# A change to a kernel

A Trainium2 kernel in raw Bass for eight cores. Each change is traced through the code before it is run; then its result is given, and at the end why.

## The inputs

The reference program's inputs, by name, type and shape, before any split over the cores:

~~~text
x: float32 [4, 128, 1024]
ctx_2048: float32 [4, 2048, 1024]
mask_BxSxS2_ff0: float32 [4, 128, 2048]
L0_xattn_Wq: float32 [1024, 1024]
L0_xattn_bq: float32 [1024]
L0_xattn_Wk: float32 [1024, 1024]
L0_xattn_bk: float32 [1024]
L0_xattn_Wv: float32 [1024, 1024]
L0_xattn_bv: float32 [1024]
L0_attn_Wq: float32 [1024, 1024]
L0_attn_Wk: float32 [1024, 1024]
L0_attn_Wv: float32 [1024, 1024]
L0_attn_Wo: float32 [1024, 1024]
L0_attn_rms_w: float32 [1024]
L0_ffn_w_gate: float32 [4096, 1024]
L0_ffn_w_up: float32 [4096, 1024]
L0_ffn_w_down: float32 [1024, 4096]
L0_ffn_ln_weight: float32 [4096]
~~~

## The kernel

This version passes the check below. Parts that the changes do not touch are left out, as marked.

~~~python
import math
from contextlib import ExitStack
import numpy as np
import concourse.bass as bass
from concourse import mybir
ALU = mybir.AluOpType
ACT = mybir.ActivationFunctionType
F32 = mybir.dt.float32
BF16 = mybir.dt.bfloat16
FP8 = mybir.dt.float8e4
I16 = mybir.dt.int16
AX = mybir.AxisListType
CORES = 8
NB = 4
P = 128
OWN = NB * P // CORES
E = 1024
EB = E // P
# ... lines 19 to 21 left out
BT = 512 // P
# ... lines 23 to 26 left out
NH = 16
HD = E // NH
KIB = 1024
# ... lines 30 to 33 left out
ULK = 3 * EB + VT
ULQ, ULV, UWO = ULK + 8, ULK + 16, ULK + 24
UNITS = ULK + 32
LOADS = [*UC[0:2], *UQ, *UC[2:4], *UK[0:4], *UC[4:8], *UK[4:8], *UC[8:12], *UV[0:4], *UC[12:], *UV[4:8], *range(ULK, UNITS)]
R, RL = 8, 4
# ... lines 39 to 48 left out
SLOT, TURN, LAST = ring_slots()
# ... lines 50 to 59 left out
ROUNDED = {"exp": 2, "keys": (4, 5, 6, 8), "merged": 12, "maximum": 15, "context": NG, "values": UP + 10,
           "decay": UP + 9, "scores": UP + 15, "norm": UP + 15, "output": DOWN,
           "hidden": DOWN + 3}
TERNARY = {"keys": (3, 4, 5, 7), "merged": 9, "maximum": 12, "context": NG, "values": UP + 8,
           "decay": UP + 8, "scores": UP + 10, "output": DOWN, "exp": 2, "hidden": DOWN + 2}
# ... lines 65 to 72 left out
def dma_order():
    before = list(zip(GATE_BEFORE + UP_BEFORE + DOWN_BEFORE, FFN_ORDER))
    order = []
    for n in range(UNITS + 1):
        order += [("f", f) for b, f in before if b == n]
        order += [("a", k) for k in LOADS[n:n + 1]]
    return order
ORDER = dma_order()
MASK_AFTER = (UC[3], UC[3], UC[7], UC[11])
def rounds_on_act(r):
# ... lines 83 to 89 stand in the diff
        def at(name, kib, shape, dt):
            return nc.alloc_sbuf_tensor_at(name, shape, dt, offset=base + int(kib * KIB))
        def f_room(f):
# ... lines 93 to 98 left out
        raw = [at(f"ffn_raw{f}", f_room(f), [P, 2048], F32) for f in range(NF)]
        w16 = [at(f"w16_{f}", f_room(f), [P, 2, 2048], I16)[:, :, 0:1024] for f in range(NF)]
        tern = [at(f"tern{f}", f_room(f - f % NG + f % NG // 4) + (2, 6, 0, 4)[f % 4], [P, 2, 1024], FP8) for f in range(DOWN)]
        tern += [at(f"tern{f}", f_room(f), [P, 2, 2048], BF16)[:, :, 0:1024] for f in range(DOWN, NF)]
        ring = [at(f"ring{s}", 128 + 4 * s, [P, 1024], F32) for s in range(R)]
        keysT = at("keysT", 188, [P, EB, 512], F32)
        x = at("x", 160, [P, E], F32)
        xT = at("xT", 164, [P, EB, P], F32)
        vnew = at("vnew", 32, [P, E], F32)
        stage = at("stage", 172, [P, E], F32)
        ktok = at("ktok", 172, [P, E], F32)
        qT = at("qT", 176, [P, EB, P], F32)
        pT = at("pT", 180, [P, BT, P], F32)
        junk = at("junk", 186, [P, 2048], FP8)
# ... lines 113 to 130 stand in the diff
        xqT = at("xqT", 184, [P, EB, OWN], BF16)
        hq16 = at("hq16", 24, [P, IH], I16)
        hqb = at("hqb", 28, [P, IH], BF16)
        hqT = at("hqT", 160, [P, IH // P, P], BF16)
        at_small = [204 * KIB]
# ... lines 136 to 149 stand in the diff
        stats = small("stats", [P, 2, 6])
        mv = small("mv", [P, 2])
        vpe = small("vpe", [P, 1])
        rstd = small("rstd", [P, 5])
        kmax = small("kmax", [P, KB])
        negmax = small("negmax", [P, KB])
        rsum = small("rsum", [P, KB])
        alpha = small("alpha", [P, KB])
# ... lines 158 to 163 stand in the diff
        wscale = small("wscale", [P, 3])
        amax = small("amax", [P, 2])
        s127 = small("s127", [P, 2])
        isx = small("isx", [P, 1])
        scg = small("scg", [P, 1])
        scu = small("scu", [P, 1])
        hss = small("hss", [P, IC])
        hmax = small("hmax", [P, IC])
        hst = small("hst", [P, 2])
        hsum = small("hsum", [P, 1])
        hsc = small("hsc", [P, 1])
        yscale = small("yscale", [P, 1])
        assert base + at_small[0] <= nc.sbuf_usable_end, (base + at_small[0], nc.sbuf_usable_end)
        ps = es.enter_context(nc.psum_tensor("ps", [P, 8, 512], F32))
        def pair(b, rows=P):
            return ps[0:rows, b:b + 2, :].rearrange("p b c -> p (b c)")
        def sem(name):
            return es.enter_context(nc.semaphore(name))
        x_landed = sem("x_landed")
        ident_landed = sem("ident_landed")
# ... lines 184 to 186 left out
        rot_landed = sem("rot_landed")
# ... lines 188 to 190 left out
        ring_landed = [sem(f"ring_landed{s}") for s in range(R)]
        ffn_landed = [sem(f"ffn_landed{s}") for s in range(NG)]
        out_landed = sem("out_landed")
# ... lines 194 to 199 stand in the diff
        unit_used = sem("unit_used")
        tx_done = sem("tx_done")
        tq_done = sem("tq_done")
# ... lines 203 to 206 left out
        own_done = sem("own_done")
# ... lines 208 to 227 left out
        exp_done = sem("exp_done")
        alpha_done = sem("alpha_done")
        pT_ready = sem("pT_ready")
# ... lines 231 to 237 stand in the diff
        lqT_done = sem("lqT_done")
        v_act, v_dve = sem("v_act"), sem("v_dve")
        a_evac = sem("a_evac")
# ... lines 241 to 248 stand in the diff
        abs_act, abs_dve = sem("abs_act"), sem("abs_dve")
        tot_ready = sem("tot_ready")
        scales = sem("scales")
# ... lines 252 to 263 left out
        y_done = sem("y_done")
        def wait_unit(eng, k):
            eng.wait_ge(ring_landed[SLOT[k]], 16 * TURN[k])
# ... lines 267 to 272 left out
        def _(sp):
            sp.dma_start(x[:], x_in).then_inc(x_landed, 16)
            sp.dma_start(ident[:], ident_in).then_inc(ident_landed, 16)
            def source(k):
                for first, units in enumerate((UQ, UK, UV)):
                    if k in units:
                        return wx[EB * first + units.index(k)]
                return ctx[UC.index(k)] if k < ULK else wl[k - ULK]
            for kind, n in ORDER:
                if kind == "a":
                    if LAST[n] is not None:
                        sp.wait_ge(unit_used, LAST[n] + 1)
                    sp.dma_start(ring[SLOT[n]][:], source(n)).then_inc(ring_landed[SLOT[n]], 16)
                else:
                    m, u = divmod(n, NG)
                    if m == 1 and u < 2:
                        sp.wait_ge(scores_done, KB)
                    elif m == 1 and u < FIRST_UP + 1:
                        sp.wait_ge(pv_done, 1)
                    elif m == 1:
                        sp.wait_ge(ternary, u + 1)
                    elif m == 2 and u < OVER_UP:
                        sp.wait_ge(ternary, UP + FIRST_UP + u + 1)
                    elif m == 2 and u < OVER_UP + 2:
                        sp.wait_ge(unit_used, UNITS)
                    elif m == 2:
                        sp.wait_ge(gate_done, u - OVER_UP - 1)
                    sp.dma_start(raw[n][:], wf[n]).then_inc(ffn_landed[n % NG], 16)
                if (kind, n) == ("a", UQ[-1]):
                    sp.dma_start(bias[:], bqk).then_inc(bias_landed, 16)
                for b, mark in enumerate(MASK_AFTER):
                    if (kind, n) == ("a", mark):
                        if b >= 2:
                            sp.wait_ge(pt_done, b - 1)
                        sp.dma_start(sc[:, b % 2, :], mask[:, 512 * b:512 * b + 512]).then_inc(mask_landed[b % 2], 16)
                if (kind, n) == ("a", UV[-1]):
# ... lines 309 to 322 stand in the diff
            nc.gpsimd.memset(ones[:], 1.0).then_inc(consts_made, 1)
# ... lines 324 to 333 stand in the diff
                    pool.wait_ge(rstd_ready, n)
                nc.gpsimd.tensor_scalar(vpe[:], v, scale, eps, ALU.mult, ALU.add).then_inc(pchain, 1)
                pool.wait_ge(pchain, n + 2)
                nc.gpsimd.tensor_tensor(rstd[:, n:n + 1], vpe[:], mhalf[:], ALU.pow).then_inc(rstd_ready, 1)
        @block.scalar
        def _(act):
            done = {"abs": 0, "round": 0, "sums": 0}
# ... lines 341 to 345 left out
            def sum_abs(upto):
                for f in FFN_ORDER[done["abs"]:upto]:
                    if sums_on_act(f):
                        wait_ffn(act, f)
                        done["sums"] += 1
                        junk_free(abs_act, done["sums"])
                        nc.scalar.activation(junk[:], raw[f][:], ACT.Abs, accum_out=absacc[:, f:f + 1],
                                             saturate=False).then_inc(abs_act, 1)
                done["abs"] = max(done["abs"], upto)
            def round_weights(upto):
                for r in range(done["round"], upto):
# ... lines 357 to 360 left out
                    nc.scalar.activation(w16[r], raw[r][:].rearrange("p (h c) -> p h c", h=2), ACT.Copy, scale=wscale[:, m:m + 1]).then_inc(round_act, 1)
                done["round"] = max(done["round"], upto)
            def take_tokens(n):
                act.wait_ge(tx_done, 2 * n + 1)
                nc.scalar.copy(xT[:, 0:4, :].rearrange("p c t -> p (c t)"), ps[:, 4, :]).then_inc(xT_act, 1)
            def take_keys(t, b=4):
                cols = slice(t % BT * P, t % BT * P + P)
                act.wait_ge(keys_transposed, 2 * t + 1)
                if t < VT:
                    ins = nc.scalar.copy(keysT[:, 0:4, cols], ps[:, b, :].rearrange("p (c t) -> p c t", c=4))
                else:
                    for c in range(4):
                        ins = nc.scalar.activation(keysT[:, c, cols], ps[:, 4, c * P:(c + 1) * P], ACT.Identity,
                                                   bias=bias[:, EB + c:EB + c + 1])
# ... lines 375 to 378 left out
            act.wait_ge(unit_used, UQ[-1] + 1)
            nc.scalar.copy(stage[:, 0:512], ps[:, 2, :]).then_inc(q_act, 1)
# ... lines 381 to 387 left out
            for b in range(KB):
# ... lines 389 to 392 left out
                nc.scalar.activation(sc[:, b % 2, :], sc[:, b % 2, :], ACT.Exp, bias=negmax[:, b:b + 1],
                                     accum_out=rsum[:, b:b + 1]).then_inc(exp_done, 1)
                if b:
                    nc.scalar.activation(alpha[:, b:b + 1], kmax[:, b - 1:b], ACT.Exp, bias=negmax[:, b:b + 1]).then_inc(alpha_done, 1)
                if b == 1:
                    act.wait_ge(unit_used, UK[-1] + 1)
                    nc.scalar.copy(ktok[:, 0:512], ps[:, 0, :]).then_inc(k_act, 1)
# ... lines 400 to 406 left out
                        take_keys(BT * (b + 1) + j)
                        if b == MEAN_BLOCK:
                            round_weights(ROUNDED["keys"][j])
# ... lines 410 to 416 stand in the diff
            act.wait_ge(ltk_done, 1)
# ... lines 418 to 438 stand in the diff
            round_weights(ROUNDED["output"])
            sum_abs(SUMMED["output"])
            for ic in range(IC):
# ... lines 442 to 452 stand in the diff
                if ic >= 2:
                    act.wait_ge(hw_done, ic - 1)
                    act.wait_ge(hsq_done, ic - 1)
                act.wait_ge(gate_done, ic + 1)
                nc.scalar.activation(hid[:, ic % 2, :], ps[:, ic, :], ACT.Silu, scale=scg[:]).then_inc(silu_done, 1)
# ... lines 458 to 460 left out
                nc.scalar.activation(junk[:, 0:512], hid[:, ic % 2, :], ACT.Square,
                                     accum_out=hss[:, ic:ic + 1], saturate=False).then_inc(hsq_done, 1)
            round_weights(ROUNDED["hidden"])
            for m in (0, 2):
                cols = slice(512 * m, 512 * m + 512)
                act.wait_ge(hscale_done, 1)
                nc.scalar.activation(hq16[:, cols], hw[:, cols], ACT.Copy, scale=hsc[:]).then_inc(hq16_act, 1)
            act.wait_ge(thq_done, 1)
            nc.scalar.copy(hqT[:, 0:8, :].rearrange("p c t -> p (c t)"), ps[:, 3, :].bitcast(BF16)).then_inc(hqT_act, 1)
# ... lines 470 to 472 left out
        def _(dve):
            count = [0]
            done = {"abs": 0, "round": 0}
            def link(ins):
                count[0] += 1
                ins.then_inc(chain, 1)
                dve.wait_ge(chain, count[0])
            def sum_abs(upto):
                for f in FFN_ORDER[done["abs"]:upto]:
                    if not sums_on_act(f):
                        wait_ffn(dve, f)
                        nc.vector.tensor_reduce(absacc[:, f:f + 1], raw[f][:], AX.X, ALU.add,
                                                apply_absolute_value=True).then_inc(abs_dve, 1)
                done["abs"] = max(done["abs"], upto)
            def mean_sum(m):
# ... lines 488 to 491 left out
                nc.vector.tensor_reduce(tot[:, m:m + 1], absacc[:, NG * m:NG * m + NG], AX.X, ALU.add).then_inc(tot_ready, 1)
# ... lines 493 to 503 left out
            def make_ternary(upto):
                for r in range(done["round"], upto):
                    m, n = divmod(r, NG)
                    scale = wscale[:, m:m + 1]
# ... lines 508 to 518 left out
            def layer_stats(src):
                for h in range(2):
                    ins = nc.vector.bn_stats(stats[:, h, :], src[:, 512 * h:512 * h + 512])
                link(ins)
                nc.vector.bn_aggr(mv[:], stats[:].rearrange("p h s -> p (h s)")).then_inc(var_ready, 1)
# ... lines 524 to 526 left out
            def take_tokens(n):
                dve.wait_ge(tx_done, 2 * n + 2)
                nc.vector.tensor_copy(xT[:, 4:8, :].rearrange("p c t -> p (c t)"), ps[:, 5, :]).then_inc(xT_dve, 1)
            dve.wait_ge(x_landed, 16)
            layer_stats(x)
            dve.wait_ge(ident_landed, 16)
            nc.vector.tensor_copy(identb[:], ident[:]).then_inc(consts_made, 1)
            normalise(stage[:], x[:], 0).then_inc(normed, 1)
            take_tokens(0)
            def take_keys(t, b=4):
                cols = slice(t % BT * P, t % BT * P + P)
# ... lines 538 to 547 left out
            dve.wait_ge(unit_used, UQ[-1] + 1)
            nc.vector.tensor_copy(stage[:, 512:E], ps[:, 3, :]).then_inc(q_dve, 1)
# ... lines 550 to 556 left out
            for b in range(KB):
# ... lines 558 to 567 left out
                nc.vector.tensor_scalar(negmax[:, b:b + 1], kmax[:, b:b + 1], -1.0, None, ALU.mult).then_inc(max_done, 1)
                if b == 1:
                    dve.wait_ge(unit_used, UK[-1] + 1)
                    nc.vector.tensor_copy(ktok[:, 512:E], ps[:, 1, :]).then_inc(k_dve, 1)
# ... lines 572 to 574 left out
                if b == KB - 1:
                    make_ternary(TERNARY["maximum"])
                    dve.wait_ge(bv_landed, 16)
                    dve.wait_ge(unit_used, UV[-1] + 1)
                    for h in range(2):
                        half = slice(512 * h, 512 * h + 512)
                        nc.vector.tensor_tensor(vnew[:, half], ps[:, h, :], vnew[:, half], ALU.add).then_inc(vnew_done, 1)
                dve.wait_ge(pt_done, b + 1)
                nc.vector.tensor_copy(pT[:].rearrange("p c t -> p (c t)"), ps[:, 7, :]).then_inc(pT_ready, 1)
                if b < KB - 1:
# ... lines 585 to 588 left out
                    dve.wait_ge(unit_used, UC[BT * b + BT - 1] + 1)
                    if b:
                        dve.wait_ge(alpha_done, b)
                        dve.wait_ge(merged, b)
                        nc.vector.scalar_tensor_tensor(octx[:], octx[:], alpha[:, b:b + 1], pair(2), ALU.mult, ALU.add).then_inc(merged, 1)
                    else:
                        nc.vector.tensor_copy(octx[:], pair(2)).then_inc(merged, 1)
# ... lines 596 to 599 left out
            for b in range(1, KB):
                before = rsum[:, 0:1] if b == 1 else den[:, b - 1:b]
                link(nc.vector.scalar_tensor_tensor(den[:, b:b + 1], before, alpha[:, b:b + 1], rsum[:, b:b + 1], ALU.mult, ALU.add))
            link(nc.vector.reciprocal(rinv[:, 0:1], den[:, KB - 1:KB]))
            link(nc.vector.tensor_tensor(rinv[:, 1:2], rinv[:, 0:1], alpha[:, KB - 1:KB], ALU.mult))
            dve.wait_ge(merged, KB - 1)
            link(nc.vector.scalar_tensor_tensor(x[:], octx[:], rinv[:, 1:2], x[:], ALU.mult, ALU.add))
            make_ternary(TERNARY["context"])
            dve.wait_ge(pv_done, 1)
            for h in range(2):
                cols = slice(512 * h, 512 * h + 512)
                nc.vector.scalar_tensor_tensor(x[:, cols], ps[:, 2 + h, :], rinv[:, 0:1], x[:, cols],
                                               ALU.mult, ALU.add).then_inc(x_added, 1)
            dve.wait_ge(x_added, 2)
# ... lines 614 to 643 stand in the diff
            dve.wait_ge(unit_used, UWO)
            nc.vector.tensor_copy(vtok[:, 512:E], ps[:, 1, :]).then_inc(v_dve, 1)
            make_ternary(TERNARY["decay"])
            dve.wait_ge(decay_landed, 16)
            for par in range(2):
                dve.wait_ge(a_done, par + 1)
# ... lines 650 to 679 stand in the diff
            dve.wait_ge(lnb_done, IC)
            sum_abs(SUMMED["products"])
            def hidden(ic):
                cols = slice(512 * ic, 512 * ic + 512)
                dve.wait_ge(up_done, ic + 1)
                dve.wait_ge(silu_done, ic + 1)
                nc.vector.scalar_tensor_tensor(hid[:, ic % 2, :], ps[:, 4 + ic, :], scu[:], hid[:, ic % 2, :],
                                               ALU.mult, ALU.mult).then_inc(hid_done, 1)
# ... lines 688 to 690 left out
                nc.vector.tensor_tensor(hw[:, cols], hid[:, ic % 2, :], lnb[:, cols], ALU.mult).then_inc(hw_done, 1)
                dve.wait_ge(hw_done, ic + 1)
                return nc.vector.tensor_reduce(hmax[:, ic:ic + 1], hw[:, cols], AX.X, ALU.max, apply_absolute_value=True)
# ... lines 694 to 698 left out
            link(ins)
            nc.vector.tensor_reduce(hst[:, 1:2], hmax[:], AX.X, ALU.max)
            dve.wait_ge(hsq_done, IC)
            nc.vector.tensor_reduce(hst[:, 0:1], hss[:], AX.X, ALU.add).then_inc(hst_ready, 1)
            dve.wait_ge(swap_done, 1)
            dve.wait_ge(hst_ready, 1)
            nc.vector.tensor_tensor(hsum[:], hst[:, 0:1], ps[:, 1, 0:1], ALU.add).then_inc(var_ready, 1)
            link(nc.vector.tensor_tensor(amax[:, 1:2], hst[:, 1:2], ps[:, 1, 1:2], ALU.max))
            round_ahead(ROUNDED_ON_DVE[2][0])
            dve.wait_ge(rstd_ready, 5)
            link(nc.vector.tensor_scalar(amax[:, 1:2], amax[:, 1:2], rstd[:, 4:5], 1e-5, ALU.mult, ALU.max))
            link(nc.vector.reciprocal(s127[:, 1:2], amax[:, 1:2]))
            nc.vector.scalar_tensor_tensor(hsc[:], s127[:, 1:2], 127.0, rstd[:, 4:5], ALU.mult, ALU.mult).then_inc(hscale_done, 1)
            dve.wait_ge(hscale_done, 1)
            for m in (1, 3):
                cols = slice(512 * m, 512 * m + 512)
                nc.vector.tensor_scalar(hq16[:, cols], hw[:, cols], hsc[:], 127.0, ALU.mult, ALU.min).then_inc(hq16_dve, 1)
            for m in range(4):
                cols = slice(512 * m, 512 * m + 512)
# ... lines 718 to 721 left out
                nc.vector.tensor_scalar(hqb[:, cols], hq16[:, cols], -128.0, 127.0, ALU.max, ALU.min).then_inc(hq_done, 1)
            make_ternary(TERNARY["hidden"])
            dve.wait_ge(thq_done, 2)
# ... lines 725 to 733 stand in the diff
                pe.wait_ge(normed, n + 1)
                for c in range(EB):
                    ins = nc.tensor.transpose(ps[:, 4 + c // 4, (c % 4) * P:(c % 4 + 1) * P],
                                              stage[:, c * P:(c + 1) * P], ident[:])
# ... lines 738 to 741 left out
            def project(units, b, chunks, lhs):
                for c in chunks:
                    wait_unit(pe, units[c])
                    for h in range(2):
# ... lines 746 to 751 stand in the diff
                    if c % 4 == 3:
                        ins.then_inc(done, 1)
            def transpose_keys(t, b=4):
# ... lines 755 to 762 left out
                transpose_features(ring[SLOT[UC[t]]] if t < VT else ktok, b, keys_transposed)
            def scores(b):
                pe.wait_ge(keysT_act, BT * (b + 1))
                pe.wait_ge(keysT_dve, BT * (b + 1))
                for c in range(EB):
                    ins = nc.tensor.matmul(ps[:, 6, :], qT[:, c, :], keysT[:, c, :], start=(c == 0), stop=(c == EB - 1))
                ins.then_inc(scores_done, 1)
            def block_values(b):
                pe.wait_ge(exp_done, b + 1)
                for c in range(BT):
                    ins = nc.tensor.transpose(ps[:, 7, c * P:(c + 1) * P], sc[:, b % 2, c * P:(c + 1) * P], ident[:])
                ins.then_inc(pt_done, 1)
                for c in range(BT):
# ... lines 776 to 784 left out
                    values = ring[SLOT[UC[t]]] if t < VT else vnew
# ... lines 786 to 788 left out
                    if t < VT:
                        ins.then_inc(unit_used, 1)
# ... lines 791 to 795 left out
            pe.wait_ge(ident_landed, 16)
# ... lines 797 to 799 left out
            project(UQ, 2, range(EB), xT)
# ... lines 801 to 809 left out
            for b, (units, chunks) in enumerate(((UK, range(0, 4)), (UK, range(4, 8)), (UV, range(0, 4)), (UV, range(4, 8)))):
# ... lines 811 to 813 left out
                if units is UV and chunks[0] == 0:
                    pe.wait_ge(k_act, 1)
                    pe.wait_ge(k_dve, 1)
                project(units, 0, chunks, xT)
                if b == MEAN_BLOCK:
                    pe.wait_ge(scales, 1)
# ... lines 820 to 841 stand in the diff
            pe.wait_ge(lqT_done, 1)
            pe.wait_ge(scales, 2)
            for par in range(2):
                rows = slice(HD * par, HD * par + HD)
                for hp in range(NH // 2):
                    ins = nc.tensor.matmul(ps[:, (5, 2)[par], hp * OWN:(hp + 1) * OWN], lkT[rows, hp, :], lqT[rows, hp, :],
                                           start=True, stop=True)
                ins.then_inc(a_done, 1)
# ... lines 850 to 880 stand in the diff
                for c in range(EB):
                    f = first + 4 * ic + c // 2
                    pe.wait_ge(ternary, f + 1)
                    for t in range(2):
                        ins = nc.tensor.matmul(ps[OWN * t:OWN * t + OWN, b + ic, :], xqT[:, c, :],
                                               tern[f][:, c % 2, 512 * t:512 * t + 512], start=(c == 0), stop=(c == EB - 1))
                ins.then_inc(done, 1)
            pe.wait_ge(lnb_done, IC)
            for ic in range(IC):
# ... lines 890 to 896 stand in the diff
                pe.wait_ge(hq_done, 2 * m + 2)
                for c in range(8):
                    j = 8 * m + c
                    ins = nc.tensor.transpose(ps[:, 3 + m, :].bitcast(BF16)[:, c * P:(c + 1) * P], hqb[:, j * P:(j + 1) * P], identb[:])
# ... lines 901 to 903 left out
            for ib in range(I // P):
# ... lines 905 to 907 left out
                for h in range(2):
                    ins = nc.tensor.matmul(ps[OWN * h:OWN * h + OWN, 2, :], hqT[:, j, OWN * t:OWN * t + OWN], tern[f][:, ib % 2, 512 * h:512 * h + 512],
                                           start=(ib == 0), stop=(ib == I // P - 1))
            ins.then_inc(down_done, 1)
def _constants(half):
    own = np.arange(OWN * half, OWN * half + OWN)
    order = np.concatenate([own, np.arange(OWN * (1 - half), OWN * (1 - half) + OWN)])
    freq = (1.0 / 1024.0) ** np.linspace(0.0, 1.0, HD // 4, dtype=np.float32)
    freq = np.concatenate([freq.astype(np.float32), np.zeros(HD // 4, np.float32)])
    theta = order.astype(np.float32)[:, None] * freq[None, :]
# ... lines 918 to 923 stand in the diff
    diff = own[None, :] - order[:, None]
# ... lines 925 to 931 stand in the diff
        for ic in range(IC):
            rows[t, ic, ic, t] = 1.0
    return rows.reshape(2 * IC, IC * P)
def kernel(**inputs):
    import concourse.bacc as _bacc
    from concourse.bass_utils import run_bass_kernel_spmd as _run
    a = {k: np.asarray(v) for k, v in inputs.items()}
    ctx = a["ctx_2048"]
    def rows(w_io):
        return w_io.reshape(EB, P, E)
    def hidden_units(w):
        return w.reshape(2, IC, 512, EB // 2, 2, P).transpose(1, 3, 5, 4, 0, 2).reshape(NG, P, 2048)
    down = a["L0_ffn_w_down"].T.reshape(NG, 2, P, E).transpose(0, 2, 1, 3).reshape(NG, P, 2048)
    shared = {
        "wx": np.concatenate([rows(a[f"L0_xattn_W{n}"].T) for n in "qkv"]),
        "bqk": np.concatenate([a[f"L0_xattn_b{n}"].reshape(EB, P) for n in "qk"]).T,
        "bv": a["L0_xattn_bv"],
        "wl": np.concatenate([rows(a[f"L0_attn_W{n}"]) for n in "kqvo"]),
        "wf": np.concatenate([hidden_units(a["L0_ffn_w_gate"]), hidden_units(a["L0_ffn_w_up"]), down]),
        "lnw_in": np.stack([a["L0_ffn_ln_weight"].reshape(2 * IC, 512), _spread()], axis=1),
        "rmsw": a["L0_attn_rms_w"].reshape(EB, P).T,
        "ident_in": np.eye(P, dtype=np.float32),
# ... lines 954 to 973 stand in the diff
        maps.append({k: one[k] if k in one else shared[k] for k in names})
    nc = _bacc.Bacc("TRN2", target_bir_lowering=False, num_devices=CORES)
    args = [nc.dram_tensor(k, maps[0][k].shape, F32, kind="ExternalInput").ap() for k in names]
    out = nc.dram_tensor("out", (OWN, E), F32, kind="ExternalOutput").ap()
    build(nc, *args, out)
    r = _run(nc, maps, core_ids=list(range(CORES)))
    return np.stack([np.concatenate([r.results[2 * b]["out"], r.results[2 * b + 1]["out"]]) for b in range(NB)])
~~~

## The check

Each version is built for the chip and then run in the instruction-level simulator with its race detector on. The run must end, and the outputs must be finite and agree with the reference within bounds. A version can fail by a data race, a semaphore race, a deadlock, NaN or inf, wrong values, a read of memory that it has not written, or a refusal by the build. The simulator fills memory that was never written with NaN and refuses most reads of bytes that still belong to an earlier tile.

## Change 1, to the kernel above

~~~diff
--- before.py
+++ after.py
@@ -83,7 +83,7 @@
     return r % NG not in ROUNDED_ON_DVE[r // NG]
 def sums_on_act(f):
     return f % NG not in SUMMED_ON_DVE[f // NG]
-def build(nc, x_in, mask, ctx, wx, bqk, bv, wl, wf, lnw_in, rmsw, rot_cos, rot_sin, decay, ident_in, swap_in, out):
+def build(nc, x_in, mask, ctx, wx, bqk, bv, wl, wf, lnw_in, rmsw, rot_in, decay, ident_in, swap_in, out):
     es = ExitStack()
     with es:
         base = (nc.sbuf_base + 31) // 32 * 32
@@ -113,18 +113,18 @@
         octx = at("octx", 168, [P, E], F32)
         sc = at("sc", 182, [P, 2, 512], F32)
         rot1 = at("rot1", 180, [P, E], F32)
-        otok = at("otok", 164, [P, E], F32)
+        otok = at("otok", 164, [P, E // 2], F32)
         asb = at("asb", 160, [P, 2, 512], F32)
-        xd = at("xd", 168, [P, E], F32)
+        xd = at("xd", 168, [P, E // 2], F32)
         rot2 = at("rot2", 172, [P, E], F32)
-        oT = at("oT", 172, [P, EB, P], F32)
+        oT = at("oT", 172, [P, EB, OWN], F32)
         lkT = at("lkT", 176, [P, EB, P], F32)
         vtok = at("vtok", 180, [P, E], F32)
         lqT = at("lqT", 184, [P, EB, OWN], F32)
-        xn3 = at("xn3", 160, [P, E], F32)
+        xn3 = at("xn3", 160, [P, E // 2], F32)
         hw = at("hw", 160, [P, IH], F32)
-        xq16 = at("xq16", 172, [P, E], I16)
-        xqb = at("xqb", 174, [P, E], BF16)
+        xq16 = at("xq16", 172, [P, E // 2], I16)
+        xqb = at("xqb", 174, [P, E // 2], BF16)
         hid = at("hid", 172, [P, 2, 512], F32)
         lnw = at("lnw", 164, [2 * IC, 2, 512], F32)
         lnb = at("lnb", 176, [P, IH], F32)
@@ -136,14 +136,13 @@
         def small(name, shape, dt=F32):
             n = int(np.prod(shape[1:])) * (2 if dt in (BF16, I16) else 4)
             t = at(name, at_small[0] / KIB, shape, dt)
-            at_small[0] += (n + 31) // 32 * 32
+            at_small[0] += (n + 7) // 8 * 8
             return t
         ident = small("ident", [P, P])
         swap = small("swap", [P, P])
         identb = small("identb", [P, P], BF16)
         ones = small("ones", [P, P])
-        cosT = small("cosT", [P, HD])
-        sinT = small("sinT", [P, HD])
+        rot = small("rot", [P, 4, HD])
         bias = small("bias", [P, 2 * EB])
         wrms = small("wrms", [P, EB])
         mhalf = small("mhalf", [P, 1])
@@ -158,6 +157,7 @@
         den = small("den", [P, KB])
         rinv = small("rinv", [P, 2])
         ssq = small("ssq", [P, 1])
+        ssum = small("ssum", [P, 1])
         absacc = small("absacc", [P, NF])
         tot = small("tot", [P, 3])
         wmean = small("wmean", [P, 3])
@@ -194,6 +194,10 @@
         consts_made = sem("consts_made")
         var_ready = sem("var_ready")
         ssq_ready = sem("ssq_ready")
+        ssum_ready = sem("ssum_ready")
+        xstats_ready = sem("xstats_ready")
+        xmax_ready = sem("xmax_ready")
+        xswap_done = sem("xswap_done")
         rstd_ready = sem("rstd_ready")
         chain = sem("chain")
         pchain = sem("pchain")
@@ -231,7 +235,7 @@
         merged = sem("merged")
         vnew_done = sem("vnew_done")
         x_added = sem("x_added")
-        xd_act, xd_dve = sem("xd_act"), sem("xd_dve")
+        xd_act = sem("xd_act")
         krot_done = sem("krot_done")
         qrot_done = sem("qrot_done")
         lkT_act, lkT_dve = sem("lkT_act"), sem("lkT_dve")
@@ -241,8 +245,6 @@
         o_act, o_dve = sem("o_act"), sem("o_dve")
         oT_act, oT_dve = sem("oT_act"), sem("oT_dve")
         xscale_done = sem("xscale_done")
-        xd_kept = sem("xd_kept")
-        xq16_done = sem("xq16_done")
         xq_done = sem("xq_done")
         xqT_done = sem("xqT_done")
         lnb_done = sem("lnb_done")
@@ -309,14 +311,13 @@
                     sp.wait_ge(ternary, FIRST_UP + 1)
                     sp.dma_start(vnew[:], bv.partition_broadcast(P)).then_inc(bv_landed, 16)
                 if (kind, n) == ("a", UC[8]):
-                    sp.dma_start(cosT[:], rot_cos).then_inc(rot_landed, 16)
-                    sp.dma_start(sinT[:], rot_sin).then_inc(rot_landed, 16)
+                    sp.dma_start(rot[:].rearrange("p k d -> p (k d)"), rot_in).then_inc(rot_landed, 16)
                     sp.dma_start(swap[:], swap_in).then_inc(ident_landed, 16)
                     sp.dma_start(wrms[:], rmsw).then_inc(wrms_landed, 16)
             sp.wait_ge(y_done, 1)
             for h in range(2):
                 sp.dma_start(out[:, 512 * h:512 * h + 512],
-                             xd[OWN * h:OWN * h + OWN, 0:512]).then_inc(out_landed, 16)
+                             xd[OWN * h:OWN * h + OWN, :]).then_inc(out_landed, 16)
             sp.wait_ge(out_landed, 32)
         @block.gpsimd
         def _(pool):
@@ -324,10 +325,10 @@
             nc.gpsimd.memset(mhalf[:], -0.5).then_inc(pchain, 1)
             pool.wait_ge(pchain, 1)
             for n, (v, scale, eps) in enumerate([(mv[:, 1:2], 1.0, 1e-5), (mv[:, 1:2], 1.0, 1e-5),
-                                                 (ssq[:], 1.0 / E, 1e-5), (mv[:, 1:2], 1.0, 1e-5),
+                                                 (ssum[:], 1.0 / E, 1e-5), (mv[:, 1:2], 1.0, 1e-5),
                                                  (hsum[:], 1.0 / I, 1e-6)]):
                 if n == 2:
-                    pool.wait_ge(ssq_ready, 1)
+                    pool.wait_ge(ssum_ready, 1)
                 else:
                     pool.wait_ge(var_ready, n + 1 if n < 2 else n)
                 if n:
@@ -410,7 +411,7 @@
             round_weights(ROUNDED["context"])
             take_tokens(1)
             act.wait_ge(own_done, 1)
-            nc.scalar.copy(xd[:, 0:512], ps[:, 6, :]).then_inc(xd_act, 1)
+            nc.scalar.copy(xd[:], ps[:, 6, :]).then_inc(xd_act, 1)
             round_weights(NG)
             act.dma_start(asb[:], decay).then_inc(decay_landed, 16)
             sum_abs(DOWN)
@@ -418,21 +419,24 @@
             nc.scalar.copy(lkT[:, 0:4, :].rearrange("p c t -> p (c t)"), ps[:, 6, :]).then_inc(lkT_act, 1)
             round_weights(ROUNDED["values"])
             act.wait_ge(ltq_done, 1)
-            nc.scalar.copy(lqT[:].rearrange("p c t -> p (c t)"), ps[:, 4, :]).then_inc(lqT_done, 1)
+            nc.scalar.copy(lqT[:].rearrange("p (h j) t -> p j h t", h=2), ps[:, 4, :].rearrange("p (j h t) -> p j h t", j=4, h=2)).then_inc(lqT_done, 1)
             act.wait_ge(unit_used, UWO)
             nc.scalar.copy(vtok[:, 0:512], ps[:, 0, :]).then_inc(v_act, 1)
             round_weights(ROUNDED["scores"])
             act.wait_ge(o_done, 1)
-            nc.scalar.copy(otok[:, 0:512], ps[:, 6, :]).then_inc(o_act, 1)
+            nc.scalar.copy(otok[:, 0:256], ps[:, 6, 0:256]).then_inc(o_act, 1)
             junk_free(ssq_ready, 1)
+            act.wait_ge(o_act, 1)
             act.wait_ge(o_dve, 1)
-            nc.scalar.activation(junk[:, 0:E], pair(6), ACT.Square, accum_out=ssq[:],
+            nc.scalar.activation(junk[:, 0:512], otok[:], ACT.Square, accum_out=ssq[:],
                                  saturate=False).then_inc(ssq_ready, 1)
             round_weights(ROUNDED["norm"])
             act.wait_ge(to_done, 1)
             act.wait_ge(wrms_landed, 16)
-            for c in range(4):
-                ins = nc.scalar.activation(oT[:, c, :], ps[:, 4, c * P:(c + 1) * P], ACT.Copy, scale=wrms[:, c:c + 1])
+            for j in range(2):
+                for h in range(2):
+                    c = 4 * h + j
+                    ins = nc.scalar.activation(oT[:, c, :], ps[:, 4, j * P + h * OWN:j * P + h * OWN + OWN], ACT.Copy, scale=wrms[:, c:c + 1])
             ins.then_inc(oT_act, 1)
             act.wait_ge(to_done, 2)
             act.dma_start(lnw[:], lnw_in).then_inc(lnw_landed, 16)
@@ -442,11 +446,9 @@
                 act.wait_ge(spread_done, ic + 1)
                 nc.scalar.copy(lnb[:, 512 * ic:512 * ic + 512], ps[:, 4 + ic, :]).then_inc(lnb_done, 1)
             sum_abs(SUMMED["residual"])
-            act.wait_ge(xscale_done, 1)
-            nc.scalar.activation(xq16[:, 0:512], xn3[:, 0:512], ACT.Copy, scale=s127[:, 0:1]).then_inc(xq16_done, 1)
             act.wait_ge(txq_done, 1)
-            nc.scalar.copy(xqT[:].rearrange("p c t -> p (c t)"), ps[:, 2, 0:256].bitcast(BF16)).then_inc(xqT_done, 1)
-            nc.scalar.copy(xd[OWN:P, 0:512], xd[OWN:P, 512:E]).then_inc(xd_kept, 1)
+            nc.scalar.copy(xqT[:].rearrange("p (h j) t -> p j h t", h=2),
+                           ps[:, 2, 0:256].bitcast(BF16).rearrange("p (j h t) -> p j h t", j=4, h=2)).then_inc(xqT_done, 1)
             sum_abs(SUMMED["tokens"])
             act.wait_ge(scg_ready, 1)
             for ic in range(IC):
@@ -614,30 +616,27 @@
             layer_stats(x)
             normalise(stage[:], x[:], 1).then_inc(normed, 1)
             take_tokens(1)
-            dve.wait_ge(own_done, 1)
-            nc.vector.tensor_copy(xd[:, 512:E], ps[:, 7, :]).then_inc(xd_dve, 1)
-            def rotate(dst, b, rows):
-                heads = "p (h d) -> p h d"
+            def rotate(dst, src, k, heads):
+                cols = slice(0, heads * HD)
+                whole = "p (h d) -> p h d"
                 halves = "p (h s d) -> p h s d"
-                table = [rows, NH, HD]
-                src = pair(b, rows)
-                nc.vector.tensor_tensor(rot1[0:rows].rearrange(heads, h=NH), src.rearrange(heads, h=NH),
-                                        cosT[0:rows].unsqueeze(1).broadcast_to(table), ALU.mult)
+                nc.vector.tensor_tensor(rot1[:, cols].rearrange(whole, h=heads), src.rearrange(whole, h=heads),
+                                        rot[:, k, :].unsqueeze(1).broadcast_to([P, heads, HD]), ALU.mult)
                 for s in range(2):
                     d = slice(32 * s, 32 * s + 32)
-                    ins = nc.vector.tensor_tensor(dst[0:rows].rearrange(halves, h=NH, s=2)[:, :, s, :],
-                                                  src.rearrange(halves, h=NH, s=2)[:, :, 1 - s, :],
-                                                  sinT[0:rows, d].unsqueeze(1).broadcast_to([rows, NH, 32]), ALU.mult)
+                    ins = nc.vector.tensor_tensor(dst[:, cols].rearrange(halves, h=heads, s=2)[:, :, s, :],
+                                                  src.rearrange(halves, h=heads, s=2)[:, :, 1 - s, :],
+                                                  rot[:, k + 1, d].unsqueeze(1).broadcast_to([P, heads, 32]), ALU.mult)
                 link(ins)
-                return nc.vector.tensor_tensor(dst[0:rows], dst[0:rows], rot1[0:rows], ALU.add)
+                return nc.vector.tensor_tensor(dst[:, cols], dst[:, cols], rot1[:, cols], ALU.add)
             make_ternary(NG)
-            dve.wait_ge(rot_landed, 32)
+            dve.wait_ge(rot_landed, 16)
             dve.wait_ge(unit_used, ULQ)
-            rotate(rot2, 0, P).then_inc(krot_done, 1)
+            rotate(rot2, pair(0), 0, NH).then_inc(krot_done, 1)
             dve.wait_ge(ltk_done, 2)
             nc.vector.tensor_copy(lkT[:, 4:8, :].rearrange("p c t -> p (c t)"), ps[:, 7, :]).then_inc(lkT_dve, 1)
             dve.wait_ge(unit_used, ULV)
-            rotate(rot2, 2, OWN).then_inc(qrot_done, 1)
+            rotate(rot2, ps[:, 2, :], 2, NH // 2).then_inc(qrot_done, 1)
             mean_sum(1)
             mean_take(1)
             make_ternary(TERNARY["values"])
@@ -650,30 +649,41 @@
                 nc.vector.tensor_tensor(asb[:, par, :], ps[:, (5, 2)[par], :], asb[:, par, :], ALU.mult).then_inc(a_evac, 1)
             make_ternary(TERNARY["scores"])
             dve.wait_ge(o_done, 1)
-            nc.vector.tensor_copy(otok[:, 512:E], ps[:, 7, :]).then_inc(o_dve, 1)
+            nc.vector.tensor_copy(otok[:, 256:512], ps[:, 7, 0:256]).then_inc(o_dve, 1)
             dve.wait_ge(to_done, 2)
             dve.wait_ge(wrms_landed, 16)
-            for c in range(4, EB):
-                ins = nc.vector.tensor_scalar(oT[:, c, :], ps[:, 3, (c - 4) * P:(c - 3) * P], wrms[:, c:c + 1], None, ALU.mult)
+            for j in range(2, 4):
+                for h in range(2):
+                    c = 4 * h + j
+                    ins = nc.vector.tensor_scalar(oT[:, c, :], ps[:, 3, (j - 2) * P + h * OWN:(j - 2) * P + h * OWN + OWN],
+                                                  wrms[:, c:c + 1], None, ALU.mult)
             ins.then_inc(oT_dve, 1)
+            dve.wait_ge(ssq_ready, 1)
+            dve.wait_ge(xswap_done, 1)
+            nc.vector.tensor_tensor(ssum[:], ssq[:], ps[:, 7, 0:1], ALU.add).then_inc(ssum_ready, 1)
             make_ternary(TERNARY["output"])
             sum_abs(SUMMED["output"])
             dve.wait_ge(unit_used, UNITS)
             dve.wait_ge(rstd_ready, 3)
-            link(nc.vector.scalar_tensor_tensor(xd[:], pair(0), rstd[:, 2:3], xd[:], ALU.mult, ALU.add))
-            layer_stats(xd)
+            dve.wait_ge(xd_act, 1)
+            link(nc.vector.scalar_tensor_tensor(xd[:], ps[:, 0, :], rstd[:, 2:3], xd[:], ALU.mult, ALU.add))
+            nc.vector.bn_stats(stats[:, 0, :], xd[:]).then_inc(xstats_ready, 1)
+            dve.wait_ge(xswap_done, 2)
+            link(nc.vector.tensor_copy(stats[:, 1, :], ps[:, 7, 0:6]))
+            nc.vector.bn_aggr(mv[:], stats[:].rearrange("p h s -> p (h s)")).then_inc(var_ready, 1)
             dve.wait_ge(var_ready, 3)
             link(nc.vector.tensor_scalar(xn3[:], xd[:], mv[:, 0:1], None, ALU.subtract))
-            link(nc.vector.tensor_reduce(amax[:, 0:1], xn3[:], AX.X, ALU.max, apply_absolute_value=True))
+            nc.vector.tensor_reduce(amax[:, 0:1], xn3[:], AX.X, ALU.max, apply_absolute_value=True).then_inc(xmax_ready, 1)
+            dve.wait_ge(xmax_ready, 1)
+            dve.wait_ge(xswap_done, 3)
+            link(nc.vector.tensor_tensor(amax[:, 0:1], amax[:, 0:1], ps[:, 7, 0:1], ALU.max))
             dve.wait_ge(rstd_ready, 4)
             link(nc.vector.tensor_scalar(amax[:, 0:1], amax[:, 0:1], rstd[:, 3:4], 1e-5, ALU.mult, ALU.max))
             link(nc.vector.reciprocal(s127[:, 0:1], amax[:, 0:1]))
             nc.vector.scalar_tensor_tensor(s127[:, 0:1], s127[:, 0:1], 127.0, rstd[:, 3:4], ALU.mult, ALU.mult).then_inc(xscale_done, 1)
             dve.wait_ge(xscale_done, 1)
-            link(nc.vector.tensor_scalar(xq16[:, 512:E], xn3[:, 512:E], s127[:, 0:1], 127.0, ALU.mult, ALU.min))
-            nc.vector.tensor_scalar(xqb[:, 512:E], xq16[:, 512:E], -128.0, 127.0, ALU.max, ALU.min).then_inc(xq_done, 1)
-            dve.wait_ge(xq16_done, 1)
-            nc.vector.tensor_scalar(xqb[:, 0:512], xq16[:, 0:512], -128.0, 127.0, ALU.max, ALU.min).then_inc(xq_done, 1)
+            link(nc.vector.tensor_scalar(xq16[:], xn3[:], s127[:, 0:1], 127.0, ALU.mult, ALU.min))
+            nc.vector.tensor_scalar(xqb[:], xq16[:], -128.0, 127.0, ALU.max, ALU.min).then_inc(xq_done, 1)
             link(nc.vector.tensor_scalar(isx[:], amax[:, 0:1], 1.0 / 127.0, None, ALU.mult))
             nc.vector.tensor_scalar(scg[:], isx[:], wmean[:, 0:1], None, ALU.mult).then_inc(scg_ready, 1)
             link(nc.vector.tensor_scalar(scu[:], isx[:], wmean[:, 1:2], None, ALU.mult))
@@ -725,9 +735,8 @@
             nc.vector.tensor_copy(hqT[:, 8:16, :].rearrange("p c t -> p (c t)"), ps[:, 4, :].bitcast(BF16)).then_inc(hqT_dve, 1)
             link(nc.vector.tensor_scalar(yscale[:], amax[:, 1:2], 1.0 / 127.0, wmean[:, 2:3], ALU.mult, ALU.mult))
             make_ternary(NF)
-            dve.wait_ge(xd_kept, 1)
             dve.wait_ge(down_done, 1)
-            nc.vector.scalar_tensor_tensor(xd[:, 0:512], ps[:, 2, :], yscale[:], xd[:, 0:512], ALU.mult, ALU.add).then_inc(y_done, 1)
+            nc.vector.scalar_tensor_tensor(xd[:], ps[:, 2, :], yscale[:], xd[:], ALU.mult, ALU.add).then_inc(y_done, 1)
         @block.tensor
         def _(pe):
             def transpose_tokens(n):
@@ -746,6 +755,16 @@
                         ins = nc.tensor.matmul(ps[:, b + h, :], lhs[:, c, :], ring[SLOT[units[c]]][:, 512 * h:512 * h + 512],
                                                start=(c == 0), stop=(c == EB - 1))
                     ins.then_inc(unit_used, 1)
+            def project_halves(units, b, chunks, lhs):
+                for c in chunks:
+                    wait_unit(pe, units[c])
+                    for h in range(2):
+                        ins = nc.tensor.matmul(ps[OWN * h:OWN * h + OWN, b, :], lhs[:, c, 0:OWN],
+                                               ring[SLOT[units[c]]][:, 512 * h:512 * h + 512],
+                                               start=(c == 0), stop=(c == EB - 1))
+                    ins.then_inc(unit_used, 1)
+            def across(src, n, done):
+                nc.tensor.matmul(ps[:, 7, 0:n], swap[:], src, start=True, stop=True).then_inc(done, 1)
             def transpose_features(src, b, done):
                 for c in range(EB):
                     ins = nc.tensor.transpose(ps[:, b + c // 4, (c % 4) * P:(c % 4 + 1) * P], src[:, c * P:(c + 1) * P], ident[:])
@@ -820,22 +839,20 @@
                 block_values(b)
             transpose_tokens(1)
             for h in range(2):
-                for t in range(2):
-                    ins = nc.tensor.matmul(ps[OWN * t:OWN * t + OWN, 6 + h, :], ident[:, 0:OWN], x[:, 512 * h:512 * h + 512],
-                                           start=True, stop=True)
+                ins = nc.tensor.matmul(ps[OWN * h:OWN * h + OWN, 6, :], ident[:, 0:OWN], x[:, 512 * h:512 * h + 512],
+                                       start=True, stop=True)
             ins.then_inc(own_done, 1)
             project(range(ULK, ULK + EB), 0, range(EB), xT)
-            project(range(ULQ, ULQ + EB), 2, range(EB), xT)
+            project_halves(range(ULQ, ULQ + EB), 2, range(EB), xT)
             pe.wait_ge(krot_done, 1)
             pe.wait_ge(xd_act, 1)
-            pe.wait_ge(xd_dve, 1)
             transpose_features(rot2, 6, ltk_done)
             project(range(ULV, ULV + EB), 0, range(MEAN_CHUNK), xT)
             mean_weight(1)
             project(range(ULV, ULV + EB), 0, range(MEAN_CHUNK, EB), xT)
             pe.wait_ge(qrot_done, 1)
-            for c in range(EB):
-                ins = nc.tensor.transpose(ps[:, 4, c * OWN:(c + 1) * OWN], rot2[0:OWN, c * P:(c + 1) * P], ident[0:OWN, 0:OWN])
+            for j in range(4):
+                ins = nc.tensor.transpose(ps[:, 4, j * P:(j + 1) * P], rot2[:, j * P:(j + 1) * P], ident[:])
             ins.then_inc(ltq_done, 1)
             pe.wait_ge(lkT_act, 1)
             pe.wait_ge(lkT_dve, 1)
@@ -850,31 +867,37 @@
             pe.wait_ge(a_evac, 2)
             pe.wait_ge(v_act, 1)
             pe.wait_ge(v_dve, 1)
-            for h in range(NH):
+            for g in range(NH // 2):
                 for t in range(2):
-                    ins = nc.tensor.matmul(ps[OWN * t:OWN * t + OWN, 6 + h // 8, (h % 8) * HD:(h % 8 + 1) * HD],
+                    h = g + t * (NH // 2)
+                    ins = nc.tensor.matmul(ps[OWN * t:OWN * t + OWN, 6 + g // 4, (g % 4) * HD:(g % 4 + 1) * HD],
                                            asb[:, h % 2, (h // 2) * OWN:(h // 2 + 1) * OWN], vtok[:, h * HD:(h + 1) * HD],
                                            start=True, stop=True)
             ins.then_inc(o_done, 1)
             pe.wait_ge(o_act, 1)
             pe.wait_ge(o_dve, 1)
-            for c in range(EB):
-                o = (c % 4) * P
-                ins = nc.tensor.transpose(ps[:, 4 - c // 4, o:o + P], otok[:, c * P:(c + 1) * P], ident[:])
-                if c % 4 == 3:
+            for j in range(4):
+                ins = nc.tensor.transpose(ps[:, 4 - j // 2, (j % 2) * P:(j % 2 + 1) * P], otok[:, j * P:(j + 1) * P], ident[:])
+                if j % 2 == 1:
                     ins.then_inc(to_done, 1)
+            pe.wait_ge(ident_landed, 32)
+            pe.wait_ge(ssq_ready, 1)
+            across(ssq[:], 1, xswap_done)
             pe.wait_ge(oT_act, 1)
             pe.wait_ge(oT_dve, 1)
-            project(range(UWO, UWO + EB), 0, range(EB), oT)
+            project_halves(range(UWO, UWO + EB), 0, range(EB), oT)
+            pe.wait_ge(xstats_ready, 1)
+            across(stats[:, 0, :], 6, xswap_done)
             pe.wait_ge(lnw_landed, 16)
             for ic in range(IC):
                 nc.tensor.matmul(ps[:, 4 + ic, :], lnw[:, 1, ic * P:(ic + 1) * P], lnw[:, 0, :],
                                  start=True, stop=True).then_inc(spread_done, 1)
+            pe.wait_ge(xmax_ready, 1)
+            across(amax[:, 0:1], 1, xswap_done)
             pe.wait_ge(consts_made, 2)
-            pe.wait_ge(xq_done, 2)
-            for c in range(EB):
-                ins = nc.tensor.transpose(ps[:, 2, :].bitcast(BF16)[:, c * OWN:(c + 1) * OWN], xqb[0:OWN, c * P:(c + 1) * P],
-                                          identb[0:OWN, 0:OWN])
+            pe.wait_ge(xq_done, 1)
+            for j in range(4):
+                ins = nc.tensor.transpose(ps[:, 2, :].bitcast(BF16)[:, j * P:(j + 1) * P], xqb[:, j * P:(j + 1) * P], identb[:])
             ins.then_inc(txq_done, 1)
             pe.wait_ge(xqT_done, 1)
             def hidden_products(first, b, ic, done):
@@ -890,7 +913,6 @@
                 hidden_products(GATE, 0, ic, gate_done)
                 hidden_products(UP, 4, ic, up_done)
             mean_weight(2)
-            pe.wait_ge(ident_landed, 32)
             pe.wait_ge(hst_ready, 1)
             nc.tensor.matmul(ps[:, 1, 0:2], swap[:], hst[:], start=True, stop=True).then_inc(swap_done, 1)
             for m in range(2):
@@ -918,6 +940,8 @@
     cos, sin = np.cos(theta), np.sin(theta)
     rot_cos = np.concatenate([cos, cos], axis=1).astype(np.float32)
     rot_sin = np.concatenate([sin, -sin], axis=1).astype(np.float32)
+    twice = np.concatenate([np.arange(OWN), np.arange(OWN)])
+    rot = np.concatenate([rot_cos, rot_sin, rot_cos[twice], rot_sin[twice]], axis=1)
     start = 2.0 ** (-2.0 ** (-(math.log2(NH) - 3)))
     slopes = np.array([start * start ** i for i in range(NH)], np.float32)
     r = np.exp(-slopes)
@@ -925,7 +949,7 @@
     decay = np.zeros((P, 2, NH // 2, OWN), np.float32)
     for h in range(NH):
         decay[:, h % 2, h // 2, :] = np.where(diff >= 0, r[h] ** np.maximum(diff, 0).astype(np.float32), 0.0)
-    return order, rot_cos, rot_sin, decay.reshape(P, 2, 512)
+    return order, rot, decay.reshape(P, 2, 512)
 def _spread():
     rows = np.zeros((2, IC, IC, 2, OWN), np.float32)
     for t in range(2):
@@ -954,20 +978,19 @@
         "swap_in": np.roll(np.eye(P, dtype=np.float32), P // 2, axis=1),
     }
     shared = {k: np.ascontiguousarray(v, dtype=np.float32) for k, v in shared.items()}
-    names = ["x_in", "mask", "ctx", "wx", "bqk", "bv", "wl", "wf", "lnw_in", "rmsw", "rot_cos", "rot_sin", "decay",
+    names = ["x_in", "mask", "ctx", "wx", "bqk", "bv", "wl", "wf", "lnw_in", "rmsw", "rot_in", "decay",
              "ident_in", "swap_in"]
     maps = []
     for core in range(CORES):
         b, half = divmod(core, 2)
-        order, rot_cos, rot_sin, decay = _constants(half)
+        order, rot, decay = _constants(half)
         old = ctx[b, :KO, :]
         mask = a["mask_BxSxS2_ff0"][b][order]
         one = {
             "x_in": a["x"][b][order],
             "mask": np.concatenate([mask[:, :KO], mask[:, KO:][:, order]], axis=1),
             "ctx": old.reshape(VT, P, E),
-            "rot_cos": rot_cos,
-            "rot_sin": rot_sin,
+            "rot_in": rot,
             "decay": decay,
         }
         one = {k: np.ascontiguousarray(v, dtype=np.float32) for k, v in one.items()}
~~~

### Trace

1. The diff, hunk by hunk.
 - `build` takes `rot_in` in place of two rotation tables.
 - `otok`, `xd`, `xn3`, `xq16`, `xqb` shrink to 512 columns; `oT` shrinks to 64 tokens.
 - `small` rounds to 8 bytes; `rot` replaces `cosT` and `sinT`; `ssum` is new.
 - Semaphores `ssum_ready`, `xstats_ready`, `xmax_ready`, `xswap_done` are new; `xd_dve`, `xd_kept`, `xq16_done` go.
 - SP: one rotation DMA, and the output is taken from all of `xd`. Pool: `ssum` with `ssum_ready`.
 - ACT: `xd` from bank 6, `lqT` by a permuted copy, `otok` 0:256, Square over `otok`, `oT` in 64-column pieces, no `xq16` half, no `xd_kept`.
 - DVE: `rotate` on P rows, `ssum`, statistics and maximum combined through bank 7, quantisation in one piece.
 - PE: `project_halves` (banks 2 and 0), `across` (bank 7), four transposes where there were eight.
 - Host: `rot` and `names`.

2. Space of `small`. The old total in bytes: 512+512+256+512+256+256 = 2304 for matrices and tables, `bias` 64, `wrms` 32, `mhalf` 32 give 2432. `stats` 64 and seven at 32 give 2720. `den`, `rinv`, `ssq`, `tot`, `wmean` at 32 and `absacc` 192 give 3072. Twelve at 32 give 3456. The new total: 2816 with `rot` at 1024, then 64+32+8 gives 2920; 48+8+8+24+4·16 gives 3072; 16+8+8+8+192+16+16 gives 3336; 16+8+8+8+8+8+16+16+8+8+8+8 = 120 gives 3456. The totals are equal (KB = IC = 4, NF = 48), so the assert sees the old value.

3. Rotation table. Four [128, 64] blocks make (128, 256), which `rot` [P, 4, 64] flattens to. `rotate(rot2, pair(0), 0, NH)` uses blocks 0 and 1; the query call uses 2 and 3, whose row is `twice`, so partition 64h+t takes token t. One DMA on `rot_landed` gives 16, and DVE waits for 16. Names and signature agree in order. This closes.

4. Query path. `project_halves` writes `ps[OWN * h:OWN * h + OWN, 2, :]`, so each half starts its own quadrants; the Trainium skill's PSUM page has the clear of a first matmul cover only the quadrants written. The transpose of chunk j puts feature 512h+128j+p of token t at column 128j+64h+t. The ACT copy sends (j, h, t) to chunk 4h+j of `lqT`, which is the chunk `lqT[rows, hp, :]` expects. `ltq_done` follows `qrot_done`, so bank 2 has been read before the scores reuse it. This closes.

5. Retention output. For g = 0, t = 1, h = 8 lands in partitions 64..127 of bank 6, columns 0:64; g = 7 goes to bank 7, columns 192:256. ACT takes 0:256 of bank 6 and DVE 0:256 of bank 7, so `otok` is [half, token] by 512. Transposes j = 0, 1 use bank 4 and j = 2, 3 bank 3; the `oT` reads with c = 4h+j match. `act.wait_ge(o_act, 1)` and `act.wait_ge(o_dve, 1)` cover the read of `otok` by Square.

6. Does anything hold the `otok` bytes until Square has read them? `otok` is 164 to 166 KiB and `lnw` is 164 to 168 KiB on partitions 0..7. ACT issues Square (`ssq_ready`), then `round_weights(ROUNDED["norm"])`, which is empty since "scores" and "norm" are both `UP + 15`, then the four `oT` activations, `act.wait_ge(to_done, 2)` and `act.dma_start(lnw[:], lnw_in)`. `to_done` comes from PE transposes, which wait on `o_act` and `o_dve` and not on `ssq_ready`. The skill's PSUM page says a sequencer waits only for earlier instructions to be dispatched. So no printed semaphore orders the Square read before the DMA write. The older Square read PSUM and lacked this exposure. The window in time is narrow, but the ordering is missing.

7. First `across`. PE waits `ident_landed` 32 (two DMAs), `ssq_ready` 1, and earlier `o_dve`, so bank 7 is free. `swap` exchanges the halves: partition p receives p±64. DVE waits `xswap_done` 1, adds SBUF `ssq` and one PSUM operand, which is legal, and raises `ssum_ready`; Pool reads `ssum` in SBUF. The next write of bank 7 waits `xstats_ready`, raised after DVE has passed `rstd_ready` 3, which needs `ssum_ready`. This closes.

8. Second `across`, traced on PE with its neighbours:
 `across(stats[:, 0, :], 6, xswap_done)` writes `ps[:, 7, 0:6]`; then `pe.wait_ge(lnw_landed, 16)`; then, for `ic` in `range(IC)`, a matmul into `ps[:, 4 + ic, :]`.
 IC is 4: up products use banks 4+ic with f = first + 4·ic + c//2 over 16 units per matrix, and `hqT` holds 16 chunks of 128. So ic = 0 writes bank 4, ic = 1 bank 5, and ic = 3 bank 7, all 128 partitions and columns 0..511.
 The reader is DVE: `dve.wait_ge(xswap_done, 2)` then `link(nc.vector.tensor_copy(stats[:, 1, :], ps[:, 7, 0:6]))`. Does PE wait for that copy before ic = 3? The only wait between is `lnw_landed`, raised by an ACT-queue DMA that depends on `to_done` 2 and not on DVE's statistics. The first DVE increment PE then waits for is `xmax_ready`, after the loop. So DVE's read of bank 7 and PE's overwrite are unordered. They touch the same bytes, and in time they are close: three short matmuls separate them. The skill's PSUM page also makes a matmul write beside a VectorE read in one bank and quadrant a collision.

9. Third `across`. PE waits `xmax_ready` 1 and writes `ps[:, 7, 0:1]`. ACT copies `lnb` from `ps[:, 7, :]` after `spread_done` 4. `xmax_ready` is raised by DVE, whose waits before it do not cover those copies, and `lnb_done` is awaited by PE only later, before the hidden products. The ACT read of bank 7 and this write are unordered too, so column 0 of the fourth `lnb` block is exposed.

10. The rest. `xq_done` is now raised once and awaited as 1. The `xqT` copy maps 128j+64h+t to chunk 4h+j as for queries. `var_ready` still reaches 3 before Pool's n = 3. `xd` is [P, 512], so the output DMA reads rows 64h of it, and the final addition covers it. No wait lost its increment, so no deadlock appears from that side.

11. Weighing. Three unordered pairs were found: Square's read against the `lnw` DMA, DVE's statistics copy against the fourth spread matmul, and ACT's `lnb` copy against the third `across`. The second is the firmest: no wait in the printed PE sequence can order it, and bank 7 is shared by construction. Wrong statistics could follow from it, but the detector should meet the unordered accesses first. The forecast is a data race, centred on bank 7.

Verdict before the run: it fails with a data race (chance of passing: 3 in 100).

### Result

The version was refused by the build.

~~~text
AssertionError: SBUF tensor stats_240 offset=228328 not aligned to 32
  line 1001, in kernel: build(nc, *args, out)
  line 149, in build: stats = small("stats", [P, 2, 6])
  line 138, in small: t = at(name, at_small[0] / KIB, shape, dt)
  line 91, in at: return nc.alloc_sbuf_tensor_at(name, shape, dt, offset=base + int(kib * KIB))
~~~

## Trying a fix

The message puts `stats` at 228328, which leaves 8 over a multiple of 32. Before it, `small` hands out 2816 + 64 + 32 bytes and then 8 for `mhalf`, 2920 in all; 228328 - 208896 - 2920 gives `base` 16512, which is aligned. The changed rounding `(n + 7) // 8 * 8` is at fault; step 2 counted only space. Every later narrow tensor has the same exposure, so 32 must return in `small`. That makes the total 4000, while a 224 KiB partition leaves 229376 - 16512 - 208896 = 3968. Six one-column scalars therefore share one tensor, giving 3840. Two orders that steps 6, 8 and 9 found missing are mended too: `across` moves to bank 1, idle after `v_dve`, and the `lnw` DMA waits for `ssq_ready`.

~~~diff
--- before.py
+++ after.py
@@ -137,5 +137,5 @@
             n = int(np.prod(shape[1:])) * (2 if dt in (BF16, I16) else 4)
             t = at(name, at_small[0] / KIB, shape, dt)
-            at_small[0] += (n + 7) // 8 * 8
+            at_small[0] += (n + 31) // 32 * 32
             return t
         ident = small("ident", [P, P])
@@ -165,13 +165,9 @@
         amax = small("amax", [P, 2])
         s127 = small("s127", [P, 2])
-        isx = small("isx", [P, 1])
-        scg = small("scg", [P, 1])
-        scu = small("scu", [P, 1])
+        scal = small("scal", [P, 6])
+        isx, scg, scu, hsum, hsc, yscale = [scal[:, k:k + 1] for k in range(6)]
         hss = small("hss", [P, IC])
         hmax = small("hmax", [P, IC])
         hst = small("hst", [P, 2])
-        hsum = small("hsum", [P, 1])
-        hsc = small("hsc", [P, 1])
-        yscale = small("yscale", [P, 1])
         assert base + at_small[0] <= nc.sbuf_usable_end, (base + at_small[0], nc.sbuf_usable_end)
         ps = es.enter_context(nc.psum_tensor("ps", [P, 8, 512], F32))
@@ -440,4 +436,5 @@
             ins.then_inc(oT_act, 1)
             act.wait_ge(to_done, 2)
+            act.wait_ge(ssq_ready, 1)
             act.dma_start(lnw[:], lnw_in).then_inc(lnw_landed, 16)
             round_weights(ROUNDED["output"])
@@ -661,5 +658,5 @@
             dve.wait_ge(ssq_ready, 1)
             dve.wait_ge(xswap_done, 1)
-            nc.vector.tensor_tensor(ssum[:], ssq[:], ps[:, 7, 0:1], ALU.add).then_inc(ssum_ready, 1)
+            nc.vector.tensor_tensor(ssum[:], ssq[:], ps[:, 1, 0:1], ALU.add).then_inc(ssum_ready, 1)
             make_ternary(TERNARY["output"])
             sum_abs(SUMMED["output"])
@@ -670,5 +667,5 @@
             nc.vector.bn_stats(stats[:, 0, :], xd[:]).then_inc(xstats_ready, 1)
             dve.wait_ge(xswap_done, 2)
-            link(nc.vector.tensor_copy(stats[:, 1, :], ps[:, 7, 0:6]))
+            link(nc.vector.tensor_copy(stats[:, 1, :], ps[:, 1, 0:6]))
             nc.vector.bn_aggr(mv[:], stats[:].rearrange("p h s -> p (h s)")).then_inc(var_ready, 1)
             dve.wait_ge(var_ready, 3)
@@ -677,5 +674,5 @@
             dve.wait_ge(xmax_ready, 1)
             dve.wait_ge(xswap_done, 3)
-            link(nc.vector.tensor_tensor(amax[:, 0:1], amax[:, 0:1], ps[:, 7, 0:1], ALU.max))
+            link(nc.vector.tensor_tensor(amax[:, 0:1], amax[:, 0:1], ps[:, 1, 0:1], ALU.max))
             dve.wait_ge(rstd_ready, 4)
             link(nc.vector.tensor_scalar(amax[:, 0:1], amax[:, 0:1], rstd[:, 3:4], 1e-5, ALU.mult, ALU.max))
@@ -765,5 +762,5 @@
                     ins.then_inc(unit_used, 1)
             def across(src, n, done):
-                nc.tensor.matmul(ps[:, 7, 0:n], swap[:], src, start=True, stop=True).then_inc(done, 1)
+                nc.tensor.matmul(ps[:, 1, 0:n], swap[:], src, start=True, stop=True).then_inc(done, 1)
             def transpose_features(src, b, done):
                 for c in range(EB):
~~~

Each `small` start is again a multiple of 32, and 3840 bytes stay below 3968 if the usable end is the full 224 KiB. The six scalars become column slices, indexed as before. Bank 1 is idle between the `vtok` copy and the gate products, so the exchanges meet neither spread matmul nor `lnb` copy. The added wait counts one increment made earlier on ACT. The risk left is a lower usable end, or a further race hidden by the refusal. Chance of passing: 77 in 100.

The patched version passed the check.

The pass confirms the refusal's cure and shows that 3840 bytes fit; not run on a chip. The 32-byte rounding cures it, giving up the 8-byte packing. The pass does not prove the bank move or the added wait separately; the wait holds ACT's queue until Square ends. "Two orders" is wrong: steps 6, 8 and 9 name three pairs. "Every later narrow tensor" is too wide: `vpe` would start at 2976 = 93·32. Left-out lines could use bank 1.

## Why change 1 failed

As `at` calls it here, the allocator takes only starts on 32-byte multiples. That rule comes from the message ("not aligned to 32"); the element-size alignment that the Trainium skill's SBUF page gives for operands is a separate rule, and 228328 satisfies it for F32. Before the change, the rounding `(n + 31) // 32 * 32` in `small`, on top of the same rounding of `base`, protected every start. The check stops at the first misaligned tensor, though several later ones are misaligned too.

On a chip. The build refuses this version, so no program exists and nothing reaches a chip.

The trace in hindsight. Step 2 went wrong. It computed the deciding number, "64+32+8 gives 2920", then compared only totals and closed on "the assert sees the old value". It assumed that any offset suits `at`. The line removed from `small` and the rounding of `base` both pointed to a 32-byte rule. Its sums themselves recount correctly: both totals are 3456.

The build stopped before any race check, so no run tested the unordered pairs of steps 6, 8 and 9 in this version. By the printed waits they hold. The patched version has none of the three: it adds `act.wait_ge(ssq_ready, 1)` before the `lnw` DMA, and all three exchanges write bank 1, which the spread matmuls and the `lnb` copies do not touch. Step 11's ranking failed because it placed a race ahead of a refusal at build.

To carry over. When a change alters the rounding of a hand-written SBUF allocator, check each resulting start offset against the alignment that the allocator requires, not only the total. A removed `+ 31` rounding may be the allocator's alignment rule.
